# A change to a kernel

A Trainium2 kernel in raw Bass. Each change is traced through the code before it is run; then its result is given, and at the end why.

## The inputs

The reference program's inputs, by name, type and shape:

~~~text
x: float32 [10000, 768]
src: int32 [2500]
dst: int32 [2500]
L0_gnn_W1: float32 [768, 768]
L0_gnn_att_src1: float32 [768]
L0_gnn_att_dst1: float32 [768]
L0_gnn_b1: float32 [768]
L0_gnn_W2: float32 [768, 768]
L0_gnn_att_src2: float32 [768]
L0_gnn_att_dst2: float32 [768]
L0_gnn_b2: float32 [768]
L1_gnn_W1: float32 [768, 768]
L1_gnn_b1: float32 [768]
L1_gnn_W2: float32 [768, 768]
L1_gnn_b2: float32 [768]
~~~

## The kernel

This version passes the check below. Parts that the changes do not touch are left out, as marked.

~~~python
from contextlib import ExitStack
import concourse.bass as bass
from concourse import mybir
P = 128
F32 = mybir.dt.float32
F16 = mybir.dt.float16
I32 = mybir.dt.int32
ALU = mybir.AluOpType
ACT = mybir.ActivationFunctionType
AX_X = mybir.AxisListType.X
RMAX = bass.bass_isa.ReduceOp.max
NEG_SLOPE = 0.2
# ... lines 13 to 18 left out
class Tile:
    def __init__(self, phase, at, i=None, step=4):
        self.phase, self.at, self.i, self.step = phase, at, i, step
    def plus(self, k):
        phase, at = self.phase, self.at + k
        if self.i is None and at >= phase["n"] and phase["next"]:
            phase, at = phase["next"], at - phase["n"]
        elif self.i is None and at < 0 and phase["before"]:
            phase, at = phase["before"], at + phase["before"]["n"]
        return Tile(phase, at, self.i, self.step)
    def exists(self, k):
        return self.i is not None or 0 <= self.plus(k).at < self.plus(k).phase["n"]
    def count(self, before, every=1):
        c = (before + self.at) // every
        return c if self.i is None else self.i * (self.step // every) + c
    @property
    def g(self):
        return self.count(self.phase["g0"])
    @property
    def slot(self):
        return (self.phase["g0"] + self.at) % 2
    @property
    def slot4(self):
        return (self.phase["g0"] + self.at) % 4
    @property
    def slot_uses(self):
        return self.count(self.phase["g0"], 2)
    @property
    def phase_uses(self):
        return self.count(0, 2)
    @property
    def pos(self):
        return self.count(self.phase["first"])
    @property
    def layer_uses(self):
        return (self.phase["first"] + self.at) // 2 if self.i is None else self.i * (self.step // 2) + (self.phase["first"] + self.at) // 2
def wait(e, sem, value):
    if not isinstance(value, int) or value > 0:
        e.wait_ge(sem, value)
def run_windows(e, phase, window, hooks=None):
    n = phase["n"]
    t = 0 if phase["before"] else -4
    starts = {start: (turns, side) for start, turns, side in phase["loops"]}
    while t < n + (0 if phase["next"] else 1):
        if hooks and t in hooks:
# ... lines 64 to 76 stand in the diff
    KC = D // P
    HALF = D // 2
    NT = -(-N // P)
    NP = NT * P
    LAST = N - (NT - 1) * P
    EC = -(-E // P)
# ... lines 83 to 86 left out
    ET = EC
    assert ET * SLOTS >= E and (ET - 1) * SLOTS < E
    PAD = NP - 1
    assert PAD >= N
    FREE = (NP - E - 1) // P
    MIXED = NT - FREE
    AGG = NP
    ROWS = NP + ET * P
# ... lines 95 to 98 left out
    for layer in (1, 2, 3, 4):
        if layer == 1:
            phases["1"] = dict(layer=1, n=NT, g0=0, first=0, mixed=False,
                               loops=[(2, ET // 2, "rank"), (42, 5, "order+mask"), (62, 3, "order")])
# ... lines 103 to 109 stand in the diff
    for name, ph in phases.items():
        ph["name"] = name
        ph["before"] = ph["next"] = None
        ph["edge0"] = {1: 0, 2: 0, 3: ET, 4: 2 * ET}[ph["layer"]]
    chain = [phases[k] for k in ("2f", "2m", "3f", "3m", "4f", "4m")]
    for one, two in zip(chain, chain[1:]):
        one["next"], two["before"] = two, one
    def all_slots(first, tiles):
        return [(first % 2, 16 * -(-tiles // 2)), (1 - first % 2, 16 * (tiles // 2))]
    table = {n: nc.dram_tensor(f"rows_{n}", [ROWS, D], F32).ap() for n in (1, 2, 3, 4)}
    pos_of = nc.dram_tensor("pos_of", [NP, 1], I32).ap()
    x1_rows = nc.dram_tensor("x1_rows", [NP, D], F32).ap()
    ctx = ExitStack()
    with ctx:
        def sb(name, shape, dt=F32):
            return ctx.enter_context(nc.sbuf_tensor(name, shape, dt))
        def sem(name):
            return ctx.enter_context(nc.semaphore(name))
        w_hi = [sb(f"w_hi{s}", [P, KC, D], F16) for s in range(3)]
        w_lo = [sb(f"w_lo{s}", [P, KC, D], F16) for s in range(3)]
        w_raw = sb("w_raw", [P, KC * D])
        w_of = {1: 0, 2: 1, 3: 2, 4: 0}
        w_scale = sb("w_scale", [P, 4, 4])
        row_in = [sb(f"row_in{s}", [P, D]) for s in range(2)]
        row_in2 = [sb(f"row_in2{s}", [P, D]) for s in range(2)]
# ... lines 135 to 153 left out
        atts_bc = {n: sb(f"atts_bc{n}", [P, D]) for n in (1, 2)}
        attd_bc = {n: sb(f"attd_bc{n}", [P, D]) for n in (1, 2)}
        ident = sb("ident", [P, P])
# ... lines 157 to 169 left out
        far_mask, same_t = masks[:, 0], masks[:, 1]
# ... lines 171 to 195 left out
        eg = [edge_mem[:, s * (D + 1):(s + 1) * (D + 1)] for s in range(2)]
        eh = [edge_mem[:, 2 + (2 + s) * D:2 + (3 + s) * D] for s in range(2)]
# ... lines 198 to 215 left out
        e_diag, e_arg, e_wt, e_wt_t = (row_iota[:, (k + 1) * P:(k + 2) * P] for k in range(4))
        ps_z = ctx.enter_context(nc.psum_tensor("ps_z", [P, 2, 512], F32))
        ps_h = [ctx.enter_context(nc.psum_tensor(f"ps_h{s}", [P, 2, 512], F32)) for s in range(2)]
        ps_e = ctx.enter_context(nc.psum_tensor("ps_e", [P, 2, 512], F32))
        SPLIT = HALF + 1
        e_lo, e_hi = ps_e[:, 0, 0:SPLIT], ps_e[:, 1, 0:D + 1 - SPLIT]
        e_den_ps = ps_e[:, 1, D - SPLIT:D + 1 - SPLIT]
        e_small = ps_e[:, 1, HALF:HALF + P]
# ... lines 224 to 239 left out
        in_ready = {name: [sem(f"in_ready{name}_{s}") for s in range(2)] for name in phases if name != "1"}
# ... lines 241 to 288 left out
        e_rows = [sem(f"e_rows{s}") for s in range(2)]
        dots_done = sem("dots_done")
# ... lines 291 to 297 left out
        max_done = sem("max_done")
        negmax_ready = sem("negmax_ready")
# ... lines 300 to 305 stand in the diff
        den_inv = sem("den_inv")
        edge_done = sem("edge_done")
# ... lines 308 to 316 left out
        GATS = (1, 2)
# ... lines 318 to 330 left out
        def _(sp):
# ... lines 332 to 337 left out
            def load_x(t):
                if t.i is None and t.at == NT - 1:
                    wait(sp, z_ready, t.g - 1)
                    sp.dma_start(row_in[t.slot][0:LAST, :], x[(NT - 1) * P:N, :]).then_inc(x_loaded[t.slot], 16)
                    return
                wait(sp, z_ready, t.g - 1)
                at = t.count(0) * P
                sp.dma_start(row_in[t.slot][:, :], x[bass.ds(at, P), :]).then_inc(x_loaded[t.slot], 16)
            def store(t):
                wait(sp, row_ready, t.g + 1)
                sp.dma_start(table[t.phase["layer"]][bass.ds(t.pos * P, P), :], row_out[t.slot][:, :]).then_inc(row_stored[t.slot], 16)
# ... lines 349 to 353 left out
            def load(t):
# ... lines 355 to 357 left out
                sp.dma_start(row_in[s][:, :], table[t.phase["layer"] - 1][bass.ds(t.pos * P, P), :]).then_inc(
                    in_ready[t.phase["name"]][s], 16)
            def edge_store(layer, h, j):
                if layer in GATS:
                    sp.wait_ge(e_out_ready, h + 1)
                else:
                    sp.wait_ge(edge_done, h + 3)
                sp.dma_start(table[layer][bass.ds(j * P + AGG, P), :], e_out[:, :]).then_inc(e_stored, 16)
            def window(t, side, i, r):
                if t.exists(4) and t.plus(4).phase["name"] in ("3f", "4f"):
                    load(t.plus(4))
                if t.exists(-1):
                    store(t.plus(-1))
                b = t.plus(1)
                if t.exists(1) and b.phase["name"] == "4f":
                    if b.i is None and b.at < 2:
                        sp.wait_ge(in_used, b.g - NT - 1)
                    else:
                        wait(sp, x1_used, b.pos - 1)
                    sp.wait_ge(x1_stored[1 - b.slot], (b.layer_uses + 1) * 16)
                    sp.dma_start(row_in2[b.slot][:, :], x1_rows[bass.ds(b.pos * P, P), :]).then_inc(x1_loaded[b.slot], 16)
                b = t.plus(3)
# ... lines 380 to 388 stand in the diff
            sp.dma_start(e_dst[0:ER, :], dst.rearrange("(p c) -> p c", c=EC)).then_inc(graph_loaded, 16)
            sp.dma_start(row_cmp[:, 0:E].bitcast(I32), row_of(dst)).then_inc(graph_loaded, 16)
            sp.sem_inc(e_stored, 16)
            def load_params():
                for n in (1, 2, 3, 4):
                    sp.dma_start(bias_bc[n][:, :], row_of(bias[n])).then_inc(params_loaded, 16)
                for n in GATS:
                    sp.dma_start(atts_bc[n][:, :], row_of(att_src[n])).then_inc(params_loaded, 16)
                    sp.dma_start(attd_bc[n][:, :], row_of(att_dst[n])).then_inc(params_loaded, 16)
# ... lines 398 to 400 left out
            run_windows(sp, phases["1"], window1, {-2: lambda: load_w(2), 42: store_positions, 74: load_params, 76: lambda: load_w(3)})
            for phase in chain:
                run_windows(sp, phase, window, {56: lambda: load_w(4)} if phase["name"] == "2f" else None)
            with sp.Fori(0, ET // 2) as i:
                for r in range(2):
                    edge_store(4, i * 2 + r + 3 * ET, i * 2 + r)
            def final_load(at, i=None):
# ... lines 408 to 414 left out
                sp.dma_start(row_in2[s][:, :], x1_rows[bass.ds(row, P), :]).then_inc(f_x1[s], 16)
            for s, v in all_slots(phases["3f"]["g0"], NT):
                sp.wait_ge(x1_stored[s], v)
            sp.wait_ge(res_ready, FREE)
# ... lines 419 to 425 left out
            for s in range(2):
                sp.wait_ge(res_stored[(s + phases["4f"]["g0"]) % 2], 16 * ((FREE + 1 - s) // 2))
                sp.wait_ge(f_stored[s], 16 * ((MIXED + 1 - s) // 2))
        @block.gpsimd
        def _(pool):
            def gate():
                pool.sem_inc(pool_gate, 1)
            def gather(to, idx, rows, done):
                pool.indirect_dma_start(out=to, out_offset=None, in_=rows,
                                        in_offset=bass.IndirectOffsetOnAxis(ap=idx[:, 0:1], axis=0)).then_inc(done, 16)
# ... lines 436 to 439 left out
            def norm_factors(t):
                s, k = t.slot4, ln_count(t)
                wait(pool, mean_var, k + 1)
                gate()
                nc.gpsimd.tensor_scalar(veps[s][:, :], mv[s][:, 1:2], EPS, UP_LN ** -2, ALU.add, ALU.mult).then_inc(var_eps, 1)
# ... lines 445 to 448 left out
                nc.gpsimd.tensor_scalar(nmr[s][:, :], mv[s][:, 0:1], rstd[s][:, 0:1], -1.0, ALU.mult, ALU.mult).then_inc(norm_ready, 1)
# ... lines 450 to 456 left out
            def find_positions(j):
                nc.gpsimd.tensor_copy(idx_s[0][:, :], sorted_src[:, bass.ds(j, 1)])
                nc.gpsimd.tensor_copy(idx_d[0][:, :], sorted_dst_i[:, bass.ds(j, 1)]).then_inc(pos_idx, 1)
# ... lines 460 to 463 left out
            def keep_positions(j):
                for k, to in enumerate((pos_src, pos_dst)):
                    pool.wait_ge(pos_found[k], j * 16 + 16)
                    gate()
                    nc.gpsimd.tensor_copy(to[:, bass.ds(j, 1)], pos_got[:, k:k + 1]).then_inc(pos_kept, 1)
            def load(t):
                phase, s, k = t.phase, t.slot, t.count(t.phase["g0"] - NT)
                if t.i is None and t.at == 0 and phase["mixed"]:
                    pool.wait_ge(e_stored, 16 * (phase["edge0"] + ET + 1))
                wait(pool, in_used, k - 1)
# ... lines 474 to 480 left out
                pool.wait_ge(idx_in_ready, (k if phase["layer"] < 4 else t.count(t.phase["g0"] - NT - FREE)) + 1)
                gate()
                if phase["name"] != "3f":
                    gather(row_in[s][:, :], idx_a[s], table[phase["layer"] - 1][0:ROWS if phase["mixed"] else NP, :],
# ... lines 485 to 487 left out
            def store_result(t):
# ... lines 489 to 491 left out
                nc.gpsimd.tensor_copy(idx_o[s][:, :], perm[:, bass.ds(t.pos, 1)]).then_inc(idx_out_ready, 1)
# ... lines 493 to 495 left out
            def edge_rows(layer, h, slot, j):
                of_src, of_dst = (sorted_src, sorted_dst_i) if layer == 1 else (pos_src, pos_dst)
                pool.wait_ge(edge_done, h + 1)
                gate()
                nc.gpsimd.tensor_copy(idx_s[slot][:, :], of_src[:, bass.ds(j, 1)])
                nc.gpsimd.tensor_copy(idx_d[slot][:, :], of_dst[:, bass.ds(j, 1)]).then_inc(eidx_ready, 1)
                pool.wait_ge(eidx_ready, h + 1)
                gate()
                gather(eg[slot][:, 0:D], idx_s[slot], table[layer][0:NP, :], e_rows[slot])
                gather(eh[slot][:, :], idx_d[slot], table[layer][0:NP, :], e_rows[slot])
            def window(t, side, i, r):
                if t.exists(4) and t.plus(4).phase["name"] != "4f":
                    load(t.plus(4))
# ... lines 509 to 517 stand in the diff
            nc.gpsimd.iota(iota_m1[:, :], [[1, P]], base=-1, channel_multiplier=0, allow_small_or_imprecise_dtypes=True)
            nc.gpsimd.iota(node_id[:, :], [[P, NT]], base=0, channel_multiplier=1, allow_small_or_imprecise_dtypes=True)
            nc.gpsimd.iota(edge_id[:, :], [[1, EC]], base=0, channel_multiplier=EC, allow_small_or_imprecise_dtypes=True)
            nc.gpsimd.iota(tile_ends[:, :], [[SLOTS, ET]], base=SLOTS, channel_multiplier=0, allow_small_or_imprecise_dtypes=True)
# ... lines 522 to 524 left out
            nc.gpsimd.memset(ident[:, :], 0.0)
            nc.gpsimd.memset(ones[:, :], 1.0).then_inc(consts_ready, 1)
            pool.wait_ge(consts_ready, 1)
            nc.gpsimd.affine_select(ident[:, :], ident[:, :], [[-1, P]], ALU.not_equal, 1.0, base=0, channel_multiplier=1)
            nc.gpsimd.affine_select(upper[:, :], ones[:, :], [[1, P]], ALU.is_gt, 0.0, base=0, channel_multiplier=-1).then_inc(consts_ready, 1)
            def all_max(layer):
                pool.wait_ge(w_max, layer)
                nc.gpsimd.partition_all_reduce(w_scale[:, layer - 1, 1:2], w_scale[:, layer - 1, 0:1], P, RMAX).then_inc(w_max_all, 1)
            all_max(1)
            run_windows(pool, phases["1"], window1,
                        {2: lambda: all_max(2), 42: lambda: pool.wait_ge(pos_stored, 16)})
            pool.wait_ge(sqrt_in, 1)
            nc.gpsimd.tensor_tensor(dinv[:, :], perm_f[:, 2, :], work[:, 2, :], ALU.pow).then_inc(sqrt_done, 1)
            pool.wait_ge(perm_ready, 1)
            pool.wait_ge(pos_kept, 2 * ET)
            for phase in chain:
# ... lines 541 to 551 stand in the diff
            for s, v in all_slots(0, 4 * NT):
                pool.wait_ge(row_stored[s], v)
            with pool.Fori(0, ET // 2) as i:
                for r in range(2):
                    edge_rows(4, i * 2 + r + 3 * ET, r, i * 2 + r)
            pool.wait_ge(e_stored, 16 * (4 * ET + 1))
            def final_gather(at, i=None):
# ... lines 559 to 562 left out
                nc.gpsimd.tensor_copy(idx_a[s][:, :], pos_agg[:, bass.ds(n + FREE, 1)])
                nc.gpsimd.tensor_copy(idx_b[s][:, :], perm[:, bass.ds(n + FREE, 1)]).then_inc(f_idx, 1)
# ... lines 565 to 580 left out
            with pool.Fori(0, (MIXED - 2) // 2) as i:
# ... lines 582 to 589 left out
        def _(act):
            def split_w(layer):
                act.wait_ge(w_scaled, layer)
                act.wait_ge(w_loaded, 16 * layer)
                if layer == 4:
                    act.wait_ge(h_ready, NT)
# ... lines 596 to 603 stand in the diff
                    wait(act, row_stored[b.slot], b.slot_uses * 16)
                    if b.phase["layer"] == 1:
                        scale = w_scale[:, 0, 0:1]
                    else:
                        act.wait_ge(grow_ready, b.count(b.phase["g0"] - NT) + 1)
                        scale = grow[b.slot4][:, 0:1]
                    if b.phase["name"] == "4f":
                        wait(act, x1_used, b.pos - 1)
                    nc.scalar.activation(pair(row_out[b.slot]), psum_pair(ps_h[b.slot]), ACT.Copy,
                                         scale=scale).then_inc(row_ready, 1)
                if t.exists(1):
                    b = t.plus(1)
# ... lines 616 to 623 stand in the diff
                    wait(act, z_turned, b.g - 1)
                    if layer in (1, 3):
                        act.wait_ge(norm_ready, ln_count(b) + 1)
                        if layer == 1:
                            wait(act, x_loaded[b.slot], (b.slot_uses + 1) * 16)
                        frm = row_in[b.slot] if layer == 1 else pre[b.slot]
                        nc.scalar.activation(z[b.slot][:, :], frm[:, :], ACT.Relu, bias=nmr[b.slot4][:, 0:1],
                                             scale=rstd[b.slot4][:, 0:1]).then_inc(z_ready, 1)
                    else:
# ... lines 633 to 641 stand in the diff
                nc.scalar.activation(e_self[:, :], lrelu[:, 1:2], ACT.Exp, bias=e_negmax[:, 0:1]).then_inc(weights_done, 1)
            def weights_turn(h):
                act.wait_ge(weights_turned, h + 1)
                nc.scalar.activation(e_wt_t[:, :], e_small, ACT.Copy).then_inc(weights_ready, 1)
            def divide(h):
                act.wait_ge(den_inv, h + 1)
                act.wait_ge(e_stored, (h + 1) * 16)
                nc.scalar.activation(e_out[:, :], e_tmp[:, :], ACT.Copy, scale=e_den[:, 1:2]).then_inc(e_out_ready, 1)
# ... lines 650 to 656 stand in the diff
                wait(pe, z_ready, t.g + 1)
                wait(pe, z_lo_ready, t.g)
                for c in range(KC):
                    last = nc.tensor.transpose(ps_z[:, c // 3, (c % 3) * P:(c % 3 + 1) * P],
                                               z[t.slot][:, c * P:(c + 1) * P], ident[:, :])
                last.then_inc(z_turned, 1)
            def products(t, side_step):
                layer, s = t.phase["layer"], t.slot
                wait(pe, z_lo_ready, t.g + 1)
                wait(pe, row_ready, t.g - 1)
                hi, lo = w_hi[w_of[layer]], w_lo[w_of[layer]]
                for c in range(KC):
# ... lines 669 to 675 left out
                    elif c % 2 == 1:
# ... lines 677 to 688 left out
            def window(t, side, i, r):
                layer = t.phase["layer"]
                if t.exists(1):
                    turn(t.plus(1))
                if t.i is None and t.at == 0 and layer > 1:
                    pe.wait_ge(w_ready, layer)
                def side_step(k):
                    if side == "order+mask" and k == 1:
                        j = i * 4 + r
# ... lines 698 to 712 stand in the diff
                    rank_mm(i * 2 + r // 2, r // 2)
                if side in ("order", "order+mask"):
# ... lines 715 to 726 stand in the diff
            def clear():
                for a in range(2):
                    last = nc.tensor.matmul(ps_e[:, a, :], e_out[:, 0:P], zeros, start=True, stop=True, skip_group_check=True)
                return last
            def prefixes():
                pe.wait_ge(mid_in, 1)
                fc = flag_cnt[:, :, :].rearrange("p a n -> p (a n)")
                nc.tensor.matmul(ps_e[:, 0, 0:2 * NT], upper[:, :], fc, start=True, stop=True, skip_group_check=True)
                nc.tensor.matmul(ps_e[:, 1, 0:2 * NT], ones[:, :], fc, start=True, stop=True, skip_group_check=True).then_inc(mid_mm, 1)
                pe.wait_ge(mid_in, 2)
                nc.tensor.transpose(ps_e[0:NT, 0, 0:P], work[:, 0, :], ident[:, :]).then_inc(mid_mm, 1)
# ... lines 738 to 742 left out
            run_windows(pe, phases["1"], window, {42: prefixes})
            pe.wait_ge(perm_ready, 1)
            clear().then_inc(e_summed, 1)
            for phase in chain:
                run_windows(pe, phase, window)
            with pe.Fori(0, ET // 2) as i:
                for r in range(2):
                    edge_mm(4, i * 2 + r + 3 * ET, r)
        @block.vector
        def _(dve):
# ... lines 753 to 758 left out
            def max_w(layer):
                dve.wait_ge(w_loaded, 16 * layer)
                V.tensor_reduce(w_scale[:, layer - 1, 0:1], w_raw[:, :], AX_X, ALU.max, apply_absolute_value=True).then_inc(w_max, 1)
# ... lines 762 to 770 left out
            def low_w(layer):
                dve.wait_ge(w_hi_ready, layer)
                V.scalar_tensor_tensor(w_lo[w_of[layer]][:, :, :].rearrange("p c n -> p (c n)"), w_raw[:, :],
                                       w_scale[:, layer - 1, 3:4],
                                       w_hi[w_of[layer]][:, :, :].rearrange("p c n -> p (c n)"),
                                       ALU.mult, ALU.subtract).then_inc(w_ready, 1)
            def prepare(t):
# ... lines 778 to 782 left out
                if layer in (1, 3):
                    rows = row_in[s]
                    if layer == 3:
                        rows = pre[s]
                        dve.wait_ge(x_ready[s], (t.layer_uses + 1) * 16)
                        wait(dve, x1_stored[s], t.layer_uses * 16)
                        wait(dve, z_ready, t.g - 1)
# ... lines 790 to 801 left out
                    if layer == 3:
                        V.tensor_scalar(grow[s4][:, :], dinv_grow[:, 0, bass.ds(t.pos, 1)], 1.0, None, ALU.mult).then_inc(grow_ready, 1)
# ... lines 804 to 806 left out
                wait(dve, z_ready, t.g - 1)
# ... lines 808 to 810 left out
                if layer == 4 and t.phase["mixed"]:
                    V.scalar_tensor_tensor(pre[s][:, :], row_in[s][:, :], dinv[:, bass.ds(t.pos, 1)], b[:, :],
                                           ALU.mult, ALU.add).then_inc(in_used, 1)
# ... lines 814 to 821 left out
                V.tensor_scalar(topc[s4][:, :], top[s4][:, :], TINY, 1.0 / UP, ALU.max, ALU.mult).then_inc(top_kept, 1)
                dve.wait_ge(top_kept, n + 1)
                V.reciprocal(shrink[s4][:, :], topc[s4][:, :]).then_inc(shrink_ready, 1)
                by = w_scale[:, 1, 2:3] if layer == 2 else dinv_grow[:, 1, bass.ds(t.pos, 1)]
                V.tensor_scalar(grow[s4][:, :], topc[s4][:, :], by, None, ALU.mult).then_inc(grow_ready, 1)
            def low_parts(t):
                wait(dve, z_hi_ready, t.g + 1)
                V.tensor_tensor(pair3(z_lo[t.slot]), psum_pair(ps_z), pair3(z_hi[t.slot]), ALU.subtract).then_inc(z_lo_ready, 1)
            def result(t):
                s = t.slot
                wait(dve, row_ready, t.g + 1)
                dve.wait_ge(x1_loaded[s], (t.layer_uses + 1) * 16)
                wait(dve, res_stored[s], t.layer_uses * 16)
# ... lines 835 to 848 stand in the diff
                    dve.wait_ge(dots_done, h * 3 + (n + 1))
                V.tensor_scalar(score[:, :], dots[:, 0:2], dots[:, 2:3], None, ALU.add).then_inc(score_done, 1)
                dve.wait_ge(score_done, h + 1)
                V.scalar_tensor_tensor(lrelu[:, :], score[:, :], NEG_SLOPE, score[:, :], ALU.mult, ALU.max).then_inc(lrelu_done, 1)
                dve.wait_ge(lrelu_done, h + 1)
                V.tensor_copy(lrelu[0:1, 0:1], e_max[1 - slot][0:1, :]).then_inc(score_fixed, 1)
                dve.wait_ge(score_fixed, h + 1)
                V.tensor_scalar(e_diag[:, :], ident[:, :], lrelu[:, 0:1], None, ALU.mult).then_inc(diag_ready, 1)
            def edge_max(h, slot, j):
                dve.wait_ge(score_rows, h + 1)
                V.tensor_tensor(e_arg[:, :], e_small, far_mask[:, bass.ds(j, 1), :].rearrange("p a q -> p (a q)"), ALU.add).then_inc(arg_done, 1)
                dve.wait_ge(arg_done, h + 1)
                V.tensor_reduce(e_top[:, :], e_arg[:, :], AX_X, ALU.max).then_inc(top_done, 1)
                dve.wait_ge(top_done, h + 1)
                V.tensor_tensor(e_max[slot][:, :], e_top[:, :], lrelu[:, 1:2], ALU.max).then_inc(max_done, 1)
                dve.wait_ge(max_done, h + 1)
                V.tensor_scalar(e_negmax[:, :], e_max[slot][:, :], -1.0, None, ALU.mult).then_inc(negmax_ready, 1)
            def edge_sums(layer, h, slot):
                dve.wait_ge(e_summed, h + 2)
                if layer in GATS:
                    V.tensor_tensor(e_den[:, 0:1], e_den_ps, e_self[:, :], ALU.add).then_inc(den_done, 1)
                    dve.wait_ge(den_done, h + 1)
                    V.scalar_tensor_tensor(e_tmp[:, 0:SPLIT], eh[slot][:, 0:SPLIT], e_self[:, 0:1], e_lo, ALU.mult, ALU.add)
                    V.scalar_tensor_tensor(e_tmp[:, SPLIT:D], eh[slot][:, SPLIT:D], e_self[:, 0:1], ps_e[:, 1, 0:D - SPLIT],
                                           ALU.mult, ALU.add).then_inc(edge_done, 1)
                    V.reciprocal(e_den[:, 1:2], e_den[:, 0:1]).then_inc(den_inv, 1)
                else:
# ... lines 876 to 885 stand in the diff
                k = c * 5
                V.scalar_tensor_tensor(row_cmp, row_iota, edge_id[:, col], row_dst, ALU.is_lt, ALU.subtract).then_inc(ranks_step, 1)
# ... lines 888 to 893 left out
                V.tensor_scalar(e_rank[:, 2, 0:1], e_rank[:, 1, 0:1], -float(SLOTS), e_rank[:, 0, 0:1], ALU.mult, ALU.add).then_inc(ranks_step, 1)
# ... lines 895 to 897 left out
                V.tensor_scalar(sorts[:, slot, 0:ET], iota_c[:, 0:ET], e_rank[:, 1, 0:1], e_f[:, 0, col], ALU.is_equal, ALU.mult)
                V.tensor_scalar(sorts[:, slot, ET:2 * ET], iota_c[:, 0:ET], e_rank[:, 1, 0:1], e_f[:, 1, col], ALU.is_equal, ALU.mult)
# ... lines 900 to 903 left out
            def node_order():
                f, cnt = flag_cnt[:, 0, :], flag_cnt[:, 1, :]
                dve.wait_ge(onehot_used, 2 + EC)
                V.tensor_copy(sorted_src[:, :], sort_ps[:, 0:ET])
                V.tensor_copy(sorted_dst_i[:, :], sort_ps[:, ET:2 * ET])
                V.tensor_copy(dst_in[:, :], sort_ps[:, ET:2 * ET])
                step(V.tensor_copy(dst_of[:, :], sort_ps[:, ET:2 * ET]))
# ... lines 911 to 924 left out
                incl, before = scan[at], scan[1 - at]
# ... lines 926 to 952 left out
                step(V.tensor_tensor(w2, w2, f, ALU.mult))
                step(V.tensor_tensor(place[:, 2, 0:NT], w2, node_id[:, :], ALU.add))
                dve.wait_ge(mid_mm, 4)
            def order_column(c, slot, at):
                dve.wait_ge(place_used, c + 1)
                o, col = onehot[:, slot, :], bass.ds(c, 1)
                V.tensor_scalar(o[:, 0:P], iota_c[:, :], place[:, 0, col], None, ALU.is_equal)
                V.tensor_scalar(o[:, P:P + NT], iota_c[:, 0:NT], place[:, 1, col], node_id_pad[:, col], ALU.is_equal, ALU.mult)
                V.tensor_scalar(o[:, P + NT:P + 2 * NT], iota_c[:, 0:NT], place[:, 1, col], place[:, 2, col], ALU.is_equal, ALU.mult)
                V.tensor_scalar(o[:, P + 2 * NT:P + 3 * NT], iota_c[:, 0:NT], place[:, 1, col], cnt_pad[:, col],
                                ALU.is_equal, ALU.mult).then_inc(place_ready, 1)
            def mask_diag(j):
                col = bass.ds(j, 1)
                V.tensor_scalar(diag2[:, 0, :], ident[:, :], dst_in[:, col], None, ALU.mult)
                V.tensor_scalar(diag2[:, 1, :], ident[:, :], dst_of[:, col], None, ALU.mult).then_inc(dst_diag, 1)
            def mask_make(j):
                col = bass.ds(j, 1)
                far = far_mask[:, col, :].rearrange("p a q -> p (a q)")
                dve.wait_ge(mask_mm, j + 1)
                V.tensor_scalar(e_arg[:, :], mask_ps[:, 0:P], dst_of[:, col], FAR, ALU.is_equal, ALU.mult).then_inc(mask_part, 1)
                V.tensor_scalar(same_t[:, col, :].rearrange("p a q -> p (a q)"), mask_ps[:, P:2 * P], dst_in[:, col], None, ALU.is_equal)
                dve.wait_ge(mask_part, j + 1)
# ... lines 975 to 998 stand in the diff
                    base = 0 if side == "order+mask" else 5 * COLS
                    for c in SHARE[r]:
# ... lines 1001 to 1008 stand in the diff
                step(V.tensor_copy(cnt_pad[:, 0:NT], flag_cnt[:, 1, :]))
            V.memset(e_src[:, :], PAD)
# ... lines 1011 to 1016 left out
            dve.sem_inc(edge_done, 2)
# ... lines 1018 to 1020 left out
            max_w(1)
            scale_w(1)
            low_w(1)
            dve.wait_ge(graph_loaded, 48)
            V.tensor_scalar(row_dst, row_cmp.bitcast(I32), 2.0, None, ALU.mult)
            V.tensor_copy(e_f[:, 0, :], e_src[:, :])
            V.tensor_copy(e_f[:, 1, :], e_dst[:, :])
            V.tensor_scalar(e_f[:, 2, :], e_dst[:, :], -2.0, None, ALU.mult)
# ... lines 1029 to 1041 left out
            step(V.tensor_tensor(work[:, 1, :], work[:, 1, :], work[:, 0, :], ALU.mult))
            step(V.tensor_tensor(pos_agg[:, :], work[:, 1, :], node_id[:, :], ALU.add))
            for s in range(2):
                V.memset(eg[s][:, D:D + 1], 1.0)
# ... lines 1046 to 1049 left out
            step(V.tensor_tensor(work[:, 0, :], dinv[:, :], dinv[:, :], ALU.mult))
            step(V.tensor_tensor(work[:, 0, :], work[:, 0, :], perm_f[:, 2, :], ALU.mult))
            step(V.tensor_scalar(work[:, 0, :], work[:, 0, :], -0.5, 1.5, ALU.mult, ALU.add))
            step(V.tensor_tensor(dinv[:, :], dinv[:, :], work[:, 0, :], ALU.mult))
            dve.sem_inc(perm_ready, 1)
            dve.wait_ge(params_loaded, 16 * 8)
            def grow3():
                scale_w(3)
                step(V.tensor_scalar(dinv_grow[:, 0, :], dinv[:, :], w_scale[:, 2, 2:3], 1.0 / UP_LN, ALU.mult, ALU.mult))
            def grow4():
# ... lines 1060 to 1070 stand in the diff
                dve.wait_ge(f_in[s], k * 16 + 16)
                dve.wait_ge(f_x1[s], k * 16 + 16)
                if i is not None or at >= 2:
                    dve.wait_ge(f_stored[s], k * 16)
                V.scalar_tensor_tensor(pre_out[s][:, :], row_in[s][:, :], dinv[:, bass.ds(n + FREE, 1)], row_in2[s][:, :],
                                       ALU.mult, ALU.add).then_inc(f_sum, 1)
                dve.wait_ge(f_sum, n + 1)
                V.tensor_tensor(pre_out[s][:, :], pre_out[s][:, :], bias_bc[4][:, :], ALU.add).then_inc(f_ready, 1)
            for s in range(2):
                dve.wait_ge(res_stored[(s + phases["4f"]["g0"]) % 2], 16 * ((FREE + 1 - s) // 2))
            final(0)
            final(1)
            with dve.Fori(0, (MIXED - 2) // 2) as i:
# ... lines 1084 to 1107 left out
~~~

## The check

Each version is built for the chip and then run in the instruction-level simulator with its race detector on. The run must end, and the outputs must be finite and agree with the reference within bounds. A version can fail by a data race, a semaphore race, a deadlock, NaN or inf, wrong values, a read of memory that it has not written, or a refusal by the build. The simulator fills memory that was never written with NaN and refuses most reads of bytes that still belong to an earlier tile.

## Change 1, to the kernel above

~~~diff
--- before.py
+++ after.py
@@ -64,13 +64,26 @@
             hooks[t]()
         if t in starts:
             turns, side = starts[t]
-            with e.Fori(0, turns) as i:
+            peel = 1 if side == "edges" else 0
+            for i in range(peel):
+                for r in range(4):
+                    window(Tile(phase, t + r), side, i, r)
+            with e.Fori(peel, turns - peel) as i:
                 for r in range(4):
                     window(Tile(phase, t + r, i), side, i, r)
+            for i in range(turns - peel, turns):
+                for r in range(4):
+                    window(Tile(phase, t + 4 * i + r), side, i, r)
             t += 4 * turns
+            if peel:
+                window(Tile(phase, t), side, turns, 0)
+                t += 1
             continue
         window(Tile(phase, t), None, None, 0)
         t += 1
+def edge_tile(i, c, tiles):
+    j = i * 2 + c
+    return j, c % 2, not isinstance(i, int) or 0 <= j < tiles
 def build(nc, x, src, dst, w, att_src, att_dst, bias, out):
     N, D = x.shape
     E = src.shape[0]
@@ -103,7 +116,7 @@
             g = NT
             continue
         phases[f"{layer}f"] = dict(layer=layer, n=FREE, g0=g, first=0, mixed=False,
-                                   loops=[(2, ET // 2, "edges"), (2 + 2 * ET, (FREE - 6 - 2 * ET) // 4, None)])
+                                   loops=[(2, ET // 2, "edges"), (3 + 2 * ET, (FREE - 7 - 2 * ET) // 4, None)])
         phases[f"{layer}m"] = dict(layer=layer, n=MIXED, g0=g + FREE, first=FREE, mixed=True,
                                    loops=[(1, (MIXED - 5) // 4, None)])
         g += NT
@@ -300,6 +313,7 @@
         weights_done = sem("weights_done")
         weights_turned = sem("weights_turned")
         weights_ready = sem("weights_ready")
+        plain_ready = sem("plain_ready")
         carry_ready = sem("carry_ready")
         e_summed = sem("e_summed")
         den_done = sem("den_done")
@@ -380,9 +394,11 @@
                 if t.exists(3) and b.phase["layer"] == 3:
                     wait(sp, x1_ready, b.pos + 1)
                     sp.dma_start(x1_rows[bass.ds(b.pos * P, P), :], pre[b.slot][:, :]).then_inc(x1_stored[b.slot], 16)
-                if side == "edges" and r % 2:
-                    j = i * 2 + r // 2
-                    edge_store(t.phase["layer"] - 1, j + t.phase["edge0"], j)
+                if side == "edges":
+                    gat = t.phase["layer"] - 1 in GATS
+                    j, _, there = edge_tile(i, r // 2 - (1 if gat else 0), ET)
+                    if there and r % 2 == (0 if gat else 1):
+                        edge_store(t.phase["layer"] - 1, j + t.phase["edge0"], j)
             load_w(1)
             sp.wait_ge(graph_padded, 1)
             sp.dma_start(e_src[0:ER, :], src.rearrange("(p c) -> p c", c=EC)).then_inc(graph_loaded, 16)
@@ -509,9 +525,10 @@
                 b = t.plus(-1)
                 if t.exists(-1) and b.phase["name"] == "4f":
                     store_result(b)
-                if side == "edges" and r % 2 == 0:
-                    j = i * 2 + r // 2
-                    edge_rows(t.phase["layer"] - 1, j + t.phase["edge0"], (r // 2) % 2, j)
+                if side == "edges" and r % 2 == 1:
+                    j, slot, there = edge_tile(i, r // 2 + 1, ET)
+                    if there:
+                        edge_rows(t.phase["layer"] - 1, j + t.phase["edge0"], slot, j)
                 if t.exists(3) and t.plus(3).phase["layer"] == 3:
                     norm_factors(t.plus(3))
             nc.gpsimd.iota(iota_c[:, :], [[1, P]], base=0, channel_multiplier=0, allow_small_or_imprecise_dtypes=True)
@@ -541,11 +558,14 @@
                 def rows_complete(layer=phase["layer"] - 1):
                     for s, v in all_slots(0, layer * NT):
                         pool.wait_ge(row_stored[s], v)
+                def first_edges(phase=phase, rows_complete=rows_complete):
+                    rows_complete()
+                    edge_rows(phase["layer"] - 1, phase["edge0"], 0, 0)
                 if phase["name"] == "2f":
                     rows_complete()
-                hooks = {} if phase["mixed"] else {2: rows_complete}
+                hooks = {} if phase["mixed"] else {1: first_edges}
                 if phase["name"] == "2f":
-                    hooks[1] = lambda: all_max(3)
+                    hooks[0] = lambda: all_max(3)
                 if phase["name"] == "2m":
                     hooks[0] = lambda: all_max(4)
                 run_windows(pool, phase, window, hooks)
@@ -596,8 +616,12 @@
                 nc.scalar.activation(w_hi[w_of[layer]][:, :, :], w_view(w_raw), ACT.Copy,
                                      scale=w_scale[:, layer - 1, 3:4]).then_inc(w_hi_ready, 1)
             def window(t, side, i, r):
-                gat = side == "edges" and t.phase["layer"] - 1 in GATS and r % 2 == 1
-                h = i * 2 + r // 2 + t.phase["edge0"] if gat else None
+                edges, gat, e0 = side == "edges", t.phase["layer"] - 1 in GATS, t.phase["edge0"]
+                if edges:
+                    j, slot, there = edge_tile(i, r // 2, ET)
+                    before, _, was_there = edge_tile(i, r // 2 - 1, ET)
+                if edges and gat and r % 2 == 0 and was_there:
+                    weights_turn(before + e0)
                 if t.exists(-1):
                     b = t.plus(-1)
                     wait(act, h_ready, b.g + 1)
@@ -616,8 +640,6 @@
                     wait(act, z_turned, b.g + 1)
                     wait(act, h_ready, b.g - 1)
                     nc.scalar.activation(pair3(z_hi[b.slot]), psum_pair(ps_z), ACT.Copy).then_inc(z_hi_ready, 1)
-                if gat:
-                    weights(h)
                 if t.exists(2):
                     b = t.plus(2)
                     layer = b.phase["layer"]
@@ -633,9 +655,19 @@
                         act.wait_ge(shrink_ready, top_count(b) + 1)
                         nc.scalar.activation(z[b.slot][:, :], pre[b.slot][:, :], ACT.Relu,
                                              scale=shrink[b.slot4][:, 0:1]).then_inc(z_ready, 1)
-                if gat:
-                    weights_turn(h)
-                    divide(h)
+                if edges and r % 2 == 0 and there:
+                    carry(t.phase["layer"] - 1, j + e0, slot, i + e0 // 2)
+                if edges and gat and r % 2 == 0 and was_there:
+                    divide(before + e0)
+                if edges and gat and r % 2 == 1 and there:
+                    weights(j + e0)
+            def carry(layer, h, slot, per_slot):
+                act.wait_ge(e_rows[slot], (per_slot + 1) * 32)
+                act.wait_ge(e_summed, h + 1)
+                if layer in GATS:
+                    act.wait_ge(dots_done, h * 3 + 1)
+                nc.scalar.activation(eg[slot][0:1, 0:SPLIT], ps_e[0:1, 0, 0:SPLIT], ACT.Copy)
+                nc.scalar.activation(eg[slot][0:1, SPLIT:D + 1], ps_e[0:1, 1, 0:D + 1 - SPLIT], ACT.Copy).then_inc(carry_ready, 1)
             def weights(h):
                 act.wait_ge(negmax_ready, h + 1)
                 nc.scalar.activation(e_wt[:, :], e_arg[:, :], ACT.Exp, bias=e_negmax[:, 0:1])
@@ -650,7 +682,10 @@
             split_w(1)
             run_windows(act, phases["1"], window, {62: lambda: split_w(2)})
             for phase in chain:
-                run_windows(act, phase, window, {"2f": {42: lambda: split_w(3)}, "2m": {13: lambda: split_w(4)}}.get(phase["name"]))
+                run_windows(act, phase, window, {"2f": {43: lambda: split_w(3)}, "2m": {13: lambda: split_w(4)}}.get(phase["name"]))
+            with act.Fori(0, ET // 2) as i:
+                for r in range(2):
+                    carry(4, i * 2 + r + 3 * ET, r, i + 3 * ET // 2)
         @block.tensor
         def _(pe):
             def turn(t):
@@ -698,15 +733,22 @@
                         pe.wait_ge(dst_diag, j + 1)
                         nc.tensor.matmul(mask_ps, ones[:, :], diag2[:, :, :].rearrange("p a q -> p (a q)"),
                                          start=True, stop=True, skip_group_check=True).then_inc(mask_mm, 1)
-                    if side == "edges" and layer - 1 in GATS and r % 2 == 1:
-                        h = i * 2 + r // 2 + t.phase["edge0"]
-                        if k == 0:
+                    if side == "edges" and k == 0:
+                        e0 = t.phase["edge0"]
+                        j, slot, there = edge_tile(i, r // 2, ET)
+                        before, slot_before, was_there = edge_tile(i, r // 2 - 1, ET)
+                        if layer - 1 not in GATS:
+                            if r % 2 == 1 and there:
+                                edge_mm(layer - 1, j + e0, slot)
+                        elif r % 2 == 0 and was_there:
+                            edge_mm(layer - 1, before + e0, slot_before)
+                        elif r % 2 == 1 and there:
+                            h = j + e0
                             pe.wait_ge(diag_ready, h + 1)
+                            pe.wait_ge(carry_ready, h + 1)
+                            wait(pe, edge_done, h + 2)
                             nc.tensor.matmul(e_small, ones[:, :], e_diag[:, :], start=True, stop=True,
                                              skip_group_check=True).then_inc(score_rows, 1)
-                        if k == 1:
-                            pe.wait_ge(weights_done, h + 1)
-                            nc.tensor.transpose(e_small, e_wt[:, :], ident[:, :]).then_inc(weights_turned, 1)
                 if t.exists(0):
                     products(t, side_step)
                 if side == "rank" and r % 2 == 1:
@@ -715,12 +757,16 @@
                     base = 0 if side == "order+mask" else 5 * COLS
                     for c in SHARE[r]:
                         order_mm(i * COLS + (base + c), c)
-                if side == "edges" and r % 2 == 1:
-                    edge_mm(layer - 1, i * 2 + r // 2 + t.phase["edge0"], r // 2)
+                if side == "edges" and layer - 1 in GATS and r % 2 == 1:
+                    pe.wait_ge(weights_done, i * 2 + (r // 2 + t.phase["edge0"] + 1))
+                    nc.tensor.transpose(e_small, e_wt[:, :], ident[:, :]).then_inc(weights_turned, 1)
             def edge_mm(layer, h, slot):
                 pe.wait_ge(carry_ready, h + 1)
                 if layer in GATS:
                     pe.wait_ge(weights_ready, h + 1)
+                else:
+                    pe.wait_ge(plain_ready, h - (2 * ET - 1))
+                    pe.wait_ge(edge_done, h + 2)
                 nc.tensor.matmul(e_lo, e_wt_t[:, :], eg[slot][:, 0:SPLIT], start=True, stop=True, skip_group_check=True)
                 nc.tensor.matmul(e_hi, e_wt_t[:, :], eg[slot][:, SPLIT:D + 1], start=True, stop=True,
                                  skip_group_check=True).then_inc(e_summed, 1)
@@ -835,14 +881,9 @@
                 V.tensor_tensor(pre_out[s][:, :], row_out[s][:, :], row_in2[s][:, :], ALU.add).then_inc(x1_used, 1)
                 dve.wait_ge(x1_used, t.pos + 1)
                 V.tensor_tensor(pre_out[s][:, :], pre_out[s][:, :], bias_bc[4][:, :], ALU.add).then_inc(res_ready, 1)
-            def carry(slot):
-                V.tensor_copy(eg[slot][0:1, 0:SPLIT], ps_e[0:1, 0, 0:SPLIT])
-                return V.tensor_copy(eg[slot][0:1, SPLIT:D + 1], ps_e[0:1, 1, 0:D + 1 - SPLIT])
             def edge_scores(layer, h, slot, per_slot):
                 dve.wait_ge(e_rows[slot], (per_slot + 1) * 32)
-                dve.wait_ge(e_summed, h + 1)
-                carry(slot).then_inc(carry_ready, 1)
-                dve.wait_ge(carry_ready, h + 1)
+                wait(dve, weights_done, h)
                 for n, (rows, att) in enumerate(((eg[slot][:, 0:D], atts_bc), (eh[slot][:, :], atts_bc), (eh[slot][:, :], attd_bc))):
                     V.tensor_tensor_reduce(e_prod[:, :], rows, att[layer][:, :], 1.0, 0.0, ALU.mult, ALU.add,
                                            dots[:, n:n + 1]).then_inc(dots_done, 1)
@@ -876,10 +917,10 @@
                     dve.wait_ge(e_stored, (h + 1) * 16)
                     V.tensor_tensor(e_out[:, 0:SPLIT], eh[slot][:, 0:SPLIT], e_lo, ALU.add)
                     V.tensor_tensor(e_out[:, SPLIT:D], eh[slot][:, SPLIT:D], ps_e[:, 1, 0:D - SPLIT], ALU.add).then_inc(edge_done, 1)
-            def edge_plain(h, slot, per_slot, j):
-                dve.wait_ge(e_rows[slot], (per_slot + 1) * 32)
-                V.tensor_scalar(e_wt_t[:, :], same_t[:, bass.ds(j, 1), :].rearrange("p a q -> p (a q)"), 1.0, None, ALU.mult)
-                carry(slot).then_inc(carry_ready, 1)
+            def edge_plain(h, j):
+                dve.wait_ge(e_summed, h + 1)
+                V.tensor_scalar(e_wt_t[:, :], same_t[:, bass.ds(j, 1), :].rearrange("p a q -> p (a q)"), 1.0, None,
+                                ALU.mult).then_inc(plain_ready, 1)
             def rank_column(c, slot):
                 col = bass.ds(c, 1)
                 dve.wait_ge(onehot_used, c + 1)
@@ -975,24 +1016,29 @@
                 V.tensor_scalar(far, e_arg[:, :], -FAR, None, ALU.add).then_inc(mask_ready, 1)
             def window(t, side, i, r):
                 layer = t.phase["layer"]
-                edges = side == "edges"
-                gat = edges and layer - 1 in GATS
-                h = i * 2 + r // 2 + t.phase["edge0"] if edges else None
+                edges, gat, e0 = side == "edges", layer - 1 in GATS, t.phase["edge0"]
+                if edges:
+                    j, slot, there = edge_tile(i, r // 2, ET)
+                    before, slot_before, was_there = edge_tile(i, r // 2 - 1, ET)
                 if t.exists(-1) and t.plus(-1).phase["name"] == "4f":
                     result(t.plus(-1))
                 if t.exists(1):
                     low_parts(t.plus(1))
-                if gat and r % 2 == 1:
-                    edge_max(h, r // 2, i * 2 + r // 2)
+                if edges and r % 2 == 0:
+                    if gat:
+                        if there:
+                            edge_scores(layer - 1, j + e0, slot, i + e0 // 2)
+                        if was_there:
+                            edge_sums(layer - 1, before + e0, slot_before)
+                    elif there:
+                        edge_plain(j + e0, j)
+                if edges and gat and r % 2 == 1:
+                    edge_max(j + e0, slot, j)
                 if side == "order+mask":
                     mask_diag(i * 4 + r)
                 ahead = 2 if layer == 1 else 3
                 if t.exists(ahead):
                     prepare(t.plus(ahead))
-                if gat and r % 2 == 0:
-                    edge_scores(layer - 1, h, r // 2, i + t.phase["edge0"] // 2)
-                if edges and not gat and r % 2 == 0:
-                    edge_plain(h, r // 2, i + t.phase["edge0"] // 2, i * 2 + r // 2)
                 if side == "rank" and r % 2 == 0:
                     rank_column(i * 2 + r // 2, r // 2)
                 if side in ("order", "order+mask"):
@@ -1001,8 +1047,8 @@
                         order_column(i * COLS + (base + c), c, c)
                 if side == "order+mask":
                     mask_make(i * 4 + r)
-                if edges and r % 2 == 1:
-                    edge_sums(layer - 1, h, r // 2)
+                if edges and not gat and r % 2 == 1:
+                    edge_sums(layer - 1, j + e0, slot)
             def mid():
                 node_order()
                 step(V.tensor_copy(node_id_pad[:, 0:NT], node_id[:, :]))
@@ -1060,11 +1106,11 @@
                 scale_w(4)
                 step(V.tensor_scalar(dinv_grow[:, 1, :], dinv[:, :], w_scale[:, 3, 2:3], None, ALU.mult))
             for phase in chain:
-                run_windows(dve, phase, window, {"2f": {1: lambda: max_w(3), 42: grow3, 54: lambda: low_w(3)},
+                run_windows(dve, phase, window, {"2f": {0: lambda: max_w(3), 43: grow3, 54: lambda: low_w(3)},
                                                  "2m": {0: lambda: max_w(4), 13: grow4, 15: lambda: low_w(4)}}.get(phase["name"]))
             with dve.Fori(0, ET // 2) as i:
                 for r in range(2):
-                    edge_plain(i * 2 + r + 3 * ET, r, i + 3 * ET // 2, i * 2 + r)
+                    edge_plain(i * 2 + r + 3 * ET, i * 2 + r)
                     edge_sums(4, i * 2 + r + 3 * ET, r)
             def final(at, i=None):
                 s, n, k = at % 2, (at if i is None else i * 2 + at), (at // 2 if i is None else i + at // 2)
~~~

### Trace

**Step 1. The hunks in order.**
- `run_windows`: an "edges" loop gets its first and last turns unrolled and one extra window, then `t += 1`. `edge_tile` is new.
- `phases`: the second loop of each "f" phase starts at `3 + 2 * ET` with `(FREE - 7 - 2 * ET) // 4` turns.
- New semaphore `plain_ready`.
- SP: `edge_store` is shifted one tile later for attention layers.
- Pool: `edge_rows` is issued one tile ahead. Hook 2 becomes hook 1 (`first_edges`), and `all_max(3)` moves from hook 1 to 0.
- ACT: `carry` (from PSUM `ps_e` into row 0 of `eg`) arrives. `weights`, `weights_turn` and `divide` move, and `split_w(3)` goes from hook 42 to 43. A layer-4 tail loop is added.
- PE: score matmul, transpose and `edge_mm` are reordered with new waits.
- DVE: `carry` removed, `edge_plain` reshaped, `edge_sums` delayed. Hooks go from `{1, 42, 54}` to `{0, 43, 54}`.

**Step 2. Loop control with numbers.** `Fori(peel, turns - peel)` followed by `range(turns - peel, turns)` reads as start and stop. Phase 1 fixes ET: its "rank" loop starts at 2 with `ET // 2` turns, the next loop starts at 42, and "order+mask" covers 5 * 4 = 20 masks through `mask_make(i * 4 + r)`. So ET = EC = 20. The edges loop takes i = 0 unrolled, i = 1..8 in the loop and i = 9 unrolled, covering t = 2..41. The extra window is t = 42, and t becomes 43. The next loop starts at 3 + 40 = 43, so its key is met. Tiles and parities agree: unrolled `t + 4 * i + r` names the same tile as the symbolic form.

**Step 3. Are edge tiles complete?** Attention store: r = 0 gives j = 2i - 1, r = 2 gives j = 2i. The first has j = -1, which `there` removes; the extra window has j = 19. Pool: `first_edges` issues tile 0; r = 1 gives 2i + 1, r = 3 gives 2i + 2; at i = 9, j = 20 is dropped. All 20 are issued once.

**Step 4. The moved carry.** Does ACT overwrite `eg` row 0 while DVE reads it? `act.wait_ge(dots_done, h * 3 + 1)` puts the write after the first dot, the only one reading `eg`. PE reads `eg` after `carry_ready >= h + 1`. For h = 0, `clear()` supplies `e_summed` = 1 and zeros. The removed wait on `carry_ready` in DVE is not needed, since `lrelu[0:1, 0:1]` is replaced from `e_max`.

**Step 5. Buffers shared between neighbouring edges.** `e_arg`, `e_negmax` and `lrelu` are held by `wait(dve, weights_done, h)`. `e_self` for h is written after `negmax_ready >= h + 1`. DVE reaches that after `score_rows`, which PE issues only after `edge_done >= h + 2`, so the sums of h - 1 have read it. For plain layers `edge_plain` waits `e_summed >= h + 1` before replacing `e_wt_t`. `plain_ready` starts at h = 40 with 40 - 39 = 1, matching its first increment.

**Step 6. PSUM banks.** PE's score matmul waits for both `carry_ready` and `edge_done`, so it does not meet readers of bank 1 of `ps_e`. ACT `carry(h + 1)` and DVE `edge_sums(h)` both become ready at `e_summed >= h + 2` and read the same banks with no order between them. The Trainium skill's PSUM page counts reads by ScalarE and VectorE on one bank and quadrant as a collision. Both only read, so values are not altered by ordering; whether the check reports that pair is not shown. It stays a possible fault.

**Step 7. Do the hooks still fire?** `run_windows` tests `if hooks and t in hooks` only at the top of the `while`, so a hook inside a loop's span is skipped. In 2f, DVE has 0, 43 and 54; ACT 43; SP 56. Hooks 0 and 43 are visited. Whether 54 is visited depends on FREE.

**Step 8. FREE.** EC = 20 means E lies in 2433..2560, so `FREE = (NP - E - 1) // P` is NT - 20, except at E = 2560, where it would be NT - 21. MIXED = 20 fits the old hooks 13 and 15 of 2m: `(20 - 5) // 4` = 3 turns from 1 reach 13. (MIXED = 21 gives 4 turns, reaching 17, and would skip them in the passing kernel, so it is excluded.)

The passing version visits 54: its loop starts at 42 with `(FREE - 46) // 4` turns, so it ends by 54 only if FREE <= 61. Hook 56 needs FREE >= 57. The lower end tightens from phase 1: its windows begin at t = -4, which indicates x loads four tiles ahead (the caller of `load_x` is left out). The last loop covers 62..73, so a looped load would reach tile 77. That must be a full tile, because the partial tile is handled only when `t.i is None`. Then NT >= 79 and FREE >= 59.

**Step 9. The new second loop.** For FREE = 59, 60 or 61, `(FREE - 47) // 4` = 3 turns. The loop covers t = 43..54 and leaves t = 55. DVE hook 54 is never tested, so `low_w(3)` is not emitted. (At FREE = 57 or 58 there would be 2 turns, ending at 51, and the hook would fire; step 8 argues against those sizes.) SP's 56 is still visited.

**Step 10. Consequence.** `low_w` is the printed increment of `w_ready`, once per layer. Without layer 3's, the count is 2 when PE reaches `pe.wait_ge(w_ready, layer)` with layer 3. If `low_w(4)` at 2m still ran, the count would be 3, and the layer-4 wait could never pass. Either way PE stops for ever, and engines waiting on `h_ready` stop with it. The waits inside `load_w(4)` are left out; a wait there for `w_raw` would stall SP sooner, also as a hang.

**Step 11. Weighing.** The skipped hook is certain on every schedule once FREE is 59 to 61. The unordered reads of `ps_e` are weaker. The forecast is a hang: PE waits on `w_ready` for an increment that the shifted loop steps over.

Verdict before the run: it deadlocks (chance of passing: 8 in 100).

### Result

The version failed with a data race.

~~~text
PsumBankConflict: PSUM bank conflict (core 0): DVE READ(ps_e) and the earlier Activation READ(ps_e) both use PSUM bank 7, partitions 0-31, and nothing orders them: the earlier instruction is Activation instruction #263 and engine DVE is only synchronized with Activation instructions through #260.
Prior Instruction I-4509 : ACT Activation out=[dt.float32@edge_mem_set+1154:[[4610, 1], [1, 384]]] in=[dt.float32@ps_e_set+512:[[1024, 1], [1, 384]], 0, 1, 0] func=ActivationFunctionType.Copy  update:S[carry_ready]++1
Current Instruction I-13871 : DVE TensorTensor wait:S[e_summed]>=2 out=[dt.float32@e_den_set:[[2, 128], [1, 1]]] in=[dt.float32@ps_e_set+895:[[1024, 128], [1, 1]], dt.float32@e_self_set:[[1, 128], [1, 1]]] op=AluOpType.add  update:S[den_done]++1
~~~

## Trying a fix

Step 6 found it: Activation #263 is `carry(1)`, DVE's `e_summed>=2` read is `edge_sums(0)`, both on bank 7. `carry` must wait for `edge_done >= h + 2`, in every layer. Step 9's skipped hook 54 remains hidden behind this; 55 follows the shifted loop.

~~~diff
--- before.py
+++ after.py
@@ -663,4 +663,5 @@
                     weights(j + e0)
             def carry(layer, h, slot, per_slot):
+                act.wait_ge(edge_done, h + 2)
                 act.wait_ge(e_rows[slot], (per_slot + 1) * 32)
                 act.wait_ge(e_summed, h + 1)
@@ -1107,5 +1108,5 @@
                 step(V.tensor_scalar(dinv_grow[:, 1, :], dinv[:, :], w_scale[:, 3, 2:3], None, ALU.mult))
             for phase in chain:
-                run_windows(dve, phase, window, {"2f": {0: lambda: max_w(3), 43: grow3, 54: lambda: low_w(3)},
+                run_windows(dve, phase, window, {"2f": {0: lambda: max_w(3), 43: grow3, 55: lambda: low_w(3)},
                                                  "2m": {0: lambda: max_w(4), 13: grow4, 15: lambda: low_w(4)}}.get(phase["name"]))
             with dve.Fori(0, ET // 2) as i:
~~~

With the initial 2, `edge_done` reaches h + 2 after `edge_sums(h - 1)`, whose PSUM reads then precede `carry(h)`. That sum needs `edge_mm(h - 1)` and `weights_turn(h - 1)`, both issued before this carry, so no cycle appears. Hook 55 is visited for FREE from 57 to 62, restoring the third `w_ready`. The main risk is a further unordered pair in the moved code or the left-out lines. A pass is likely. Chance of passing: 83 in 100.

The patched version passed the check.

The pass confirms that the patch cures the conflict: carry waits in every layer; it was not run on a chip. What goes is the overlap of `carry(h)` with the sums before it, which in attention layers also stand behind `edge_scores(h)` on DVE. The forecast's account of `weights_turn(h - 1)` is false for plain layers, which call none; `edge_mm(h - 1)` lies behind the `e_summed >= h + 1` wait that `carry(h)` already has. The hook edit was not tested alone; its need rests on the trace: the input shapes give `FREE` = (10112 - 2500 - 1) // 128 = 59, where the shifted loop covers 54.

## Why change 1 failed

The rule is on the Trainium skill's PSUM page: reads by ScalarE and VectorE on one bank and 32-partition quadrant collide when they come at the same time. `carry` reads one partition and `edge_sums` 128, so they share a quadrant.

In the kernel before the change, `carry` and `edge_sums` were both on DVE's queue, so no two engines met.

A run on a chip would go wrong if the reads overlap: the page measures `PSUM_COLLISION` and wrong data for colliding readers.

The trace in hindsight. Step 6 found the pair and the shared threshold, then set it aside: "Both only read, so values are not altered by ordering; whether the check reports that pair is not shown." The PSUM page it cited states that ScalarE-read with VectorE-read collides and mostly returns wrong data, so the first half of that sentence is false. The second half was open before the run, since the check lists a data race without naming bank conflicts.

Step 11 then ranked the hang first. The conflict arises at edges 0 and 1, early in 2f; the `w_ready` wait for layer 3 stands at the start of 3f, so even a certain hang comes later.

The hang of steps 7 to 10 was not run. Its arithmetic holds for FREE 59 to 61, a range that step 8 draws in part from an inference about the left-out caller of `load_x`. The patched version moves the hook to 55 and passes; no run shows hook 54 with the conflict cured, so this second fault is shown by the trace alone, with `FREE` = 59 from the input shapes. Step 10's "Either way PE stops for ever" also passes over a point in its second branch: layer 3 would read `w_lo[2]`, which among the printed lines only `low_w(3)` writes, so the check could fail there before the layer-4 wait.

To carry over. When a PSUM read moves to another engine, check that some chain of waits orders it against every other engine's access to the same bank and quadrant, reads included; an equal threshold on one semaphore does not by itself order the two.
